# Attention phase: per-item destination-score table and lookup operands moved to bfloat16 as a three-part split, with the table fill shared between two engines

A Trainium2 kernel in raw Bass, reviewed for correctness before it was run.

## The reference

~~~python
import numpy as np
import jax
import jax.numpy as jnp
def _softmax(x, axis=-1):
    return jax.nn.softmax(x, axis=axis)
def _gelu(x):
    return jax.nn.gelu(x, approximate=True)
def _silu(x):
    return jax.nn.silu(x)
def _sigmoid(x):
    return jax.nn.sigmoid(x)
def _layernorm(x, axis=-1, eps=1e-05):
    m = jnp.mean(x, axis=axis, keepdims=True)
    v = jnp.var(x, axis=axis, keepdims=True)
    return (x - m) / jnp.sqrt(v + eps)
def _scatter_add(tgt, idx, src, axis=0):
    return tgt.at[idx].add(src)
def _segment_sum(src, seg, n):
    return jax.ops.segment_sum(src, seg, n)
kernel_name = 'mk_gnn_preln_d4_gnn_r8_4fb028'
def setup_inputs(seed: int=0):
    np.random.seed(seed)
    _w = jnp.asarray
    def _rec_inputs():
        import jax
        import jax.numpy as jnp
        _gk = jax.random.key(seed)
        x = -0.0002117 + 1 * jax.random.normal(jax.random.fold_in(_gk, 1), (6250, 256), jnp.float32)
        _s = jax.random.randint(jax.random.fold_in(_gk, 2), (50000,), 0, 6250, jnp.int32)
        _d = jax.random.randint(jax.random.fold_in(_gk, 3), (50000,), 0, 6250, jnp.int32)
        _loop = jnp.arange(6250, dtype=jnp.int32)
        src = jnp.concatenate([_s, _d, _loop])
        dst = jnp.concatenate([_d, _s, _loop])
        _o = jnp.argsort(dst, stable=True)
        src = src[_o]
        dst = dst[_o]
        edge_type_8 = jax.random.randint(jax.random.fold_in(_gk, 13), (106250,), 0, 8, jnp.int32)
        return (x, src, dst, edge_type_8)
    x, src, dst, edge_type_8 = _rec_inputs()
    def _L0_gnn_setup():
        import jax, jax.numpy as jnp
        import numpy as np
        N_NODES = 12500
        N_EDGES = 400000
        IN_FEATS = 256
        OUT_FEATS = 256
        key = jax.random.key(seed)
        k1, k2, k3, k4 = jax.random.split(key, 4)
        x = jax.random.normal(k1, (N_NODES, IN_FEATS), dtype=jnp.float32)
        edge_index = jax.random.randint(k2, (2, N_EDGES), 0, N_NODES, dtype=jnp.int64)
        bound = 1.0 / np.sqrt(2 * IN_FEATS)
        W = jax.random.uniform(k3, (OUT_FEATS, 2 * IN_FEATS), minval=-bound, maxval=bound, dtype=jnp.float32)
        b = jax.random.uniform(k4, (OUT_FEATS,), minval=-bound, maxval=bound, dtype=jnp.float32)
        return {'x': x, 'edge_index': edge_index, 'W': W, 'b': b}
    _L0_gnn_all = _L0_gnn_setup()
    _L0_gnn_in = {k: v for k, v in _L0_gnn_all.items() if k in ('W', 'b')}
    del _L0_gnn_all
    def _L1_gnn_setup():
        import jax, jax.numpy as jnp
        import numpy as np
        N, E, H, R = (6250, 100000, 256, 8)
        LN_EPS = 1e-05
        def _rgcn_layer(node_states, edge_index, edge_type_ids, W_rel, W_root, bias, ln_gamma, ln_beta):
            n, h = node_states.shape
            r = W_rel.shape[0]
            src, dst = (edge_index[0], edge_index[1])
            seg = dst * r + edge_type_ids
            msgs = node_states[src]
            sums = jax.ops.segment_sum(msgs, seg, num_segments=n * r).reshape(n, r, h)
            counts = jax.ops.segment_sum(jnp.ones((src.shape[0],), node_states.dtype), seg, num_segments=n * r).reshape(n, r, 1)
            mean = sums / jnp.maximum(counts, 1.0)
            agg = jnp.einsum('nrh,rho->no', mean, W_rel)
            conv = agg + node_states @ W_root + bias
            updated = jax.nn.gelu(conv, approximate=False)
            x = updated + node_states
            mu = jnp.mean(x, axis=-1, keepdims=True)
            var = jnp.mean(jnp.square(x - mu), axis=-1, keepdims=True)
            return ln_gamma * (x - mu) * jax.lax.rsqrt(var + LN_EPS) + ln_beta
        key = jax.random.key(seed)
        ks = jax.random.split(key, 6)
        node_states = jax.random.normal(ks[0], (N, H), dtype=jnp.float32)
        edge_index = jax.random.randint(ks[1], (2, E), 0, N, dtype=jnp.int64)
        edge_type_ids = jax.random.randint(ks[2], (E,), 0, R, dtype=jnp.int64)
        scale = 1.0 / np.sqrt(H)
        W_rel = jax.random.normal(ks[3], (R, H, H), dtype=jnp.float32) * scale
        W_root = jax.random.normal(ks[4], (H, H), dtype=jnp.float32) * scale
        bias = jnp.zeros((H,), dtype=jnp.float32)
        ln_gamma = jnp.ones((H,), dtype=jnp.float32)
        ln_beta = jnp.zeros((H,), dtype=jnp.float32)
        return {'node_states': node_states, 'edge_index': edge_index, 'edge_type_ids': edge_type_ids, 'W_rel': W_rel, 'W_root': W_root, 'bias': bias, 'ln_gamma': ln_gamma, 'ln_beta': ln_beta}
    _L1_gnn_all = _L1_gnn_setup()
    _L1_gnn_in = {k: v for k, v in _L1_gnn_all.items() if k in ('W_rel', 'W_root', 'bias', 'ln_gamma', 'ln_beta')}
    del _L1_gnn_all
    def _L2_gnn_setup():
        import jax, jax.numpy as jnp
        import numpy as np
        NEG = -1000.0
        SLOPE = 0.01
        N_NODES, N_EDGES, D_IN, D_OUT, N_HEADS = (12500, 200000, 256, 64, 4)
        key = jax.random.key(seed)
        k0, k1, k2, k3, k4 = jax.random.split(key, 5)
        h = jax.random.normal(k0, (N_NODES, D_IN), jnp.float32)
        src = jax.random.randint(k1, (N_EDGES,), 0, N_NODES)
        dst = jax.random.randint(k2, (N_EDGES,), 0, N_NODES)
        W = jax.random.normal(k3, (N_HEADS, D_IN, D_OUT), jnp.float32) / np.sqrt(D_IN)
        att = jax.random.normal(k4, (N_HEADS, 2 * D_OUT), jnp.float32) / np.sqrt(2.0 * D_OUT)
        return {'h': h, 'W': W, 'att': att, 'src': src, 'dst': dst}
    _L2_gnn_all = _L2_gnn_setup()
    _L2_gnn_in = {k: v for k, v in _L2_gnn_all.items() if k in ('W', 'att')}
    del _L2_gnn_all
    def _L3_gnn_setup():
        import jax, jax.numpy as jnp
        import numpy as np
        N = 6250
        E = 100000
        F = 256
        H = 256
        def prelu(z, a):
            return jnp.where(z > 0, z, a * z)
        key = jax.random.key(seed)
        ks = jax.random.split(key, 8)
        sf = 1.0 / np.sqrt(F)
        sh = 1.0 / np.sqrt(H)
        return {'x': jax.random.normal(ks[0], (N, F), jnp.float32), 'senders': jax.random.randint(ks[1], (E,), 0, N, jnp.int32), 'receivers': jax.random.randint(ks[2], (E,), 0, N, jnp.int32), 'W_pre': jax.random.normal(ks[3], (F, H), jnp.float32) * sf, 'b_pre': jnp.zeros((H,), jnp.float32), 'alpha_pre': jnp.full((H,), 0.25, jnp.float32), 'W_mp': jax.random.normal(ks[4], (H, H), jnp.float32) * sh, 'b_mp': jnp.zeros((H,), jnp.float32), 'alpha_mp': jnp.full((H,), 0.25, jnp.float32), 'W_post': jax.random.normal(ks[5], (H, F), jnp.float32) * sh, 'b_post': jnp.zeros((F,), jnp.float32)}
    _L3_gnn_all = _L3_gnn_setup()
    _L3_gnn_in = {k: v for k, v in _L3_gnn_all.items() if k in ('W_pre', 'b_pre', 'alpha_pre', 'W_mp', 'b_mp', 'alpha_mp', 'W_post', 'b_post')}
    del _L3_gnn_all
    return {'x': x, 'src': src, 'dst': dst, 'edge_type_8': edge_type_8, 'L0_gnn_W': _L0_gnn_in['W'], 'L0_gnn_b': _L0_gnn_in['b'], 'L1_gnn_W_rel': _L1_gnn_in['W_rel'], 'L1_gnn_W_root': _L1_gnn_in['W_root'], 'L1_gnn_bias': _L1_gnn_in['bias'], 'L1_gnn_ln_gamma': _L1_gnn_in['ln_gamma'], 'L1_gnn_ln_beta': _L1_gnn_in['ln_beta'], 'L2_gnn_W': _L2_gnn_in['W'], 'L2_gnn_att': _L2_gnn_in['att'], 'L3_gnn_W_pre': _L3_gnn_in['W_pre'], 'L3_gnn_b_pre': _L3_gnn_in['b_pre'], 'L3_gnn_alpha_pre': _L3_gnn_in['alpha_pre'], 'L3_gnn_W_mp': _L3_gnn_in['W_mp'], 'L3_gnn_b_mp': _L3_gnn_in['b_mp'], 'L3_gnn_alpha_mp': _L3_gnn_in['alpha_mp'], 'L3_gnn_W_post': _L3_gnn_in['W_post'], 'L3_gnn_b_post': _L3_gnn_in['b_post']}
def reference(x, src, dst, edge_type_8, L0_gnn_W, L0_gnn_b, L1_gnn_W_rel, L1_gnn_W_root, L1_gnn_bias, L1_gnn_ln_gamma, L1_gnn_ln_beta, L2_gnn_W, L2_gnn_att, L3_gnn_W_pre, L3_gnn_b_pre, L3_gnn_alpha_pre, L3_gnn_W_mp, L3_gnn_b_mp, L3_gnn_alpha_mp, L3_gnn_W_post, L3_gnn_b_post):
    import jax
    import jax.numpy as jnp
    def _L0_gnn_ref(x, edge_index, W, b):
        import jax, jax.numpy as jnp
        import numpy as np
        N_NODES = 12500
        N_EDGES = 400000
        IN_FEATS = 256
        OUT_FEATS = 256
        dst, src = (edge_index[0], edge_index[1])
        agg = jnp.zeros_like(x).at[dst].set(x[src])
        h = jnp.concatenate((x, agg), axis=-1)
        return h @ W.T + b
    def _L1_gnn_ref(node_states, edge_index, edge_type_ids, W_rel, W_root, bias, ln_gamma, ln_beta):
        import jax, jax.numpy as jnp
        import numpy as np
        N, E, H, R = (6250, 100000, 256, 8)
        LN_EPS = 1e-05
        def _rgcn_layer(node_states, edge_index, edge_type_ids, W_rel, W_root, bias, ln_gamma, ln_beta):
            n, h = node_states.shape
            r = W_rel.shape[0]
            src, dst = (edge_index[0], edge_index[1])
            seg = dst * r + edge_type_ids
            msgs = node_states[src]
            sums = jax.ops.segment_sum(msgs, seg, num_segments=n * r).reshape(n, r, h)
            counts = jax.ops.segment_sum(jnp.ones((src.shape[0],), node_states.dtype), seg, num_segments=n * r).reshape(n, r, 1)
            mean = sums / jnp.maximum(counts, 1.0)
            agg = jnp.einsum('nrh,rho->no', mean, W_rel)
            conv = agg + node_states @ W_root + bias
            updated = jax.nn.gelu(conv, approximate=False)
            x = updated + node_states
            mu = jnp.mean(x, axis=-1, keepdims=True)
            var = jnp.mean(jnp.square(x - mu), axis=-1, keepdims=True)
            return ln_gamma * (x - mu) * jax.lax.rsqrt(var + LN_EPS) + ln_beta
        return _rgcn_layer(node_states, edge_index, edge_type_ids, W_rel, W_root, bias, ln_gamma, ln_beta)
    def _L2_gnn_ref(h, W, att, src, dst):
        import jax, jax.numpy as jnp
        import numpy as np
        NEG = -1000.0
        SLOPE = 0.01
        N_NODES, N_EDGES, D_IN, D_OUT, N_HEADS = (12500, 200000, 256, 64, 4)
        N = h.shape[0]
        H, _, F = W.shape
        z = jnp.einsum('nd,hdf->nhf', h, W)
        a_src, a_dst = (att[:, :F], att[:, F:])
        es = jnp.einsum('nhf,hf->nh', z, a_src)
        ed = jnp.einsum('nhf,hf->nh', z, a_dst)
        e = jax.nn.leaky_relu(es[src] + ed[dst], SLOPE)
        e = jnp.where(e == 0.0, NEG, e)
        m = jax.ops.segment_max(e, dst, num_segments=N)
        m = jnp.where(jnp.isfinite(m), m, 0.0)
        ex = jnp.exp(e - m[dst])
        denom = jax.ops.segment_sum(ex, dst, num_segments=N)
        safe = jnp.where(denom[dst] > 0.0, denom[dst], 1.0)
        alpha = ex / safe
        out = jax.ops.segment_sum(alpha[:, :, None] * z[src], dst, num_segments=N)
        return out.reshape(N, H * F)
    def _L3_gnn_ref(x, senders, receivers, W_pre, b_pre, alpha_pre, W_mp, b_mp, alpha_mp, W_post, b_post):
        import jax, jax.numpy as jnp
        import numpy as np
        N = 6250
        E = 100000
        F = 256
        H = 256
        def prelu(z, a):
            return jnp.where(z > 0, z, a * z)
        n = x.shape[0]
        h = prelu(x @ W_pre + b_pre, alpha_pre)
        m = h @ W_mp + b_mp
        agg = jax.ops.segment_sum(m[senders], receivers, num_segments=n)
        h2 = prelu(agg, alpha_mp) + h
        return jax.nn.relu(h2 @ W_post + b_post)
    edge_index = jnp.stack([src, dst])
    h = jnp.maximum(_layernorm(x, axis=-1), 0.0)
    x = x + _L0_gnn_ref(h, edge_index, L0_gnn_W, L0_gnn_b)
    h = jnp.maximum(_layernorm(x, axis=-1), 0.0)
    x = x + _L1_gnn_ref(h, edge_index, edge_type_8, L1_gnn_W_rel, L1_gnn_W_root, L1_gnn_bias, L1_gnn_ln_gamma, L1_gnn_ln_beta)
    h = jnp.maximum(_layernorm(x, axis=-1), 0.0)
    x = x + _L2_gnn_ref(h, L2_gnn_W, L2_gnn_att, src, dst)
    h = jnp.maximum(_layernorm(x, axis=-1), 0.0)
    x = x + _L3_gnn_ref(h, src, dst, L3_gnn_W_pre, L3_gnn_b_pre, L3_gnn_alpha_pre, L3_gnn_W_mp, L3_gnn_b_mp, L3_gnn_alpha_mp, L3_gnn_W_post, L3_gnn_b_post)
    return x
_drawn_inputs = setup_inputs
def setup_inputs(seed=0):
    import zlib
    import numpy as np
    out = dict(_drawn_inputs(seed))
    spreads = {'L1_gnn_bias': (0.0, 0.278),
     'L1_gnn_ln_gamma': (1.0, 0.2),
     'L1_gnn_ln_beta': (0.0, 0.1),
     'L3_gnn_b_pre': (0.0, 0.1),
     'L3_gnn_alpha_pre': (0.25, 0.2),
     'L3_gnn_b_mp': (0.0, 0.1),
     'L3_gnn_alpha_mp': (0.25, 0.2),
     'L3_gnn_b_post': (0.0, 0.469)}
    factors = {'L2_gnn_att': 3.905}
    for name, (base, spread) in spreads.items():
        noise = np.random.default_rng([zlib.crc32(name.encode()), seed]).standard_normal(out[name].shape)
        drawn = base * np.exp(spread * noise) if base else spread * noise
        out[name] = jnp.asarray(drawn.astype(out[name].dtype))
    for name, factor in factors.items():
        out[name] = (out[name] * factor).astype(out[name].dtype)
    return out
~~~

## The kernel before

This version passed the check below.

Parts that the change does not touch are left out, as marked.

~~~python
import concourse.bass as bass
from concourse import mybir
from contextlib import ExitStack
FP32 = mybir.dt.float32
BF16 = mybir.dt.bfloat16
I32 = mybir.dt.int32
ALU = mybir.AluOpType
ACT = mybir.ActivationFunctionType
AX = mybir.AxisListType
N, D, E = 6250, 256, 106250
R, H, F = 8, 4, 64
P = 128
NT = 50
NP = NT * P
RT = 49
LAST = N - (RT - 1) * P
CH = -(-E // P)
EP = CH * P
CG = -(-CH // P)
FULLP = E // CH
REST = E - FULLP * CH
U = 16
ITEMS = -(-(CH + RT - 1) // U) * U
IG = -(-ITEMS // P)
LC, LCH = 125, 850
LG = -(-LCH // P)
LU = 25
LP = 9
NHI, NLO = 98, 64
PADDST = 8191.0
OOB = 60000.0
BIG = 1.0e30
EPS = 1e-5
# ... lines 34 to 44 left out
def build(nc, A, out):
    top = ExitStack()
    with top:
        def dram(name, shape, dt=FP32):
            return nc.dram_tensor(name, shape, dt).ap()
# ... lines 50 to 64 left out
        def sb(name, shape, dt=FP32, ctx=top):
            return ctx.enter_context(nc.sbuf_tensor(name, shape, dt))
        X = sb("X", [P, NT, D])
# ... lines 68 to 103 left out
class Phase:
# ... lines 105 to 112 left out
    def sb(self, name, shape, dt=FP32):
        return self.ctx.enter_context(self.nc.sbuf_tensor(f"{self.name}_{name}", shape, dt))
    def ps(self, name, shape, dt=FP32):
        return self.ctx.enter_context(self.nc.psum_tensor(f"{self.name}_{name}", shape, dt))
    def sem(self, name):
        self.sems.append(self.nc.alloc_semaphore(f"{self.name}_{name}"))
        return self.sems[-1]
def setup(env):
    nc, A = env["nc"], env["A"]
    X, ident, iota = env["X"], env["ident"], env["iota"]
    with Phase(nc, "su") as ph:
# ... lines 124 to 150 left out
        with nc.Block() as block:
# ... lines 152 to 264 left out
            def _(pe):
                pe.wait_ge(cs, 1)
                pe.wait_ge(cst, 6)
                pe.matmul(psb[:, :], ones[:, :], cnt[:, :], start=True, stop=True).then_inc(bs, 1)
                pe.wait_ge(its, 1)
                pe.wait_ge(pl, 2)
# ... lines 271 to 293 left out
def scan_flags(env, b, source):
# ... lines 295 to 299 left out
    with nc.Block() as block:
        @block.sync
        def _(sp):
            sp.wait_ge(fl, 2)
            row = lambda a: a.rearrange("(a f) -> a f", a=1)
            sp.dma_start(cur, dst.rearrange("(p f) -> p f", f=w)).then_inc(ld, 16)
            sp.dma_start(prv[0:1, 1:w], row(dst[0:w - 1])).then_inc(ld, 16)
            sp.dma_start(prv[1:P, :], dst[w - 1:n - 1].rearrange("(p f) -> p f", f=w)).then_inc(ld, 16)
            sp.dma_start(nxt[0:P - 1, :], dst[1:n - w + 1].rearrange("(p f) -> p f", f=w)).then_inc(ld, 16)
            sp.dma_start(nxt[P - 1:P, 0:w - 1], row(dst[n - w + 1:n])).then_inc(ld, 16)
            sp.wait_ge(ld, 80)
        @block.vector
# ... lines 312 to 321 left out
def seg_weights(env):
    nc = env["nc"]
    with Phase(nc, "sw") as ph:
# ... lines 325 to 328 left out
        with nc.Block() as block:
            @block.vector
            def _(v):
                chain = Chain(v, b["dve"], b["n"])
                v.wait_ge(loaded, 32)
                chain(v.scalar_tensor_tensor(out=tf, in0=sf, scalar=-float(R), in1=tf, op0=ALU.mult, op1=ALU.add))
                chain(v.memset(wsum, 0.0))
# ... lines 336 to 351 left out
            def _(sp):
                sp.dma_start(tf, scan_view(env["rel_d"])).then_inc(loaded, 16)
                sp.dma_start(sf, scan_view(env["src_d"])).then_inc(loaded, 16)
                sp.wait_ge(fin, 1)
                sp.dma_start(scan_view(env["wgt_d"]), eq).then_inc(put, 16)
# ... lines 357 to 407 left out
def items(env):
    nc = env["nc"]
    with Phase(nc, "it") as ph:
# ... lines 411 to 416 left out
        with nc.Block() as block:
            @block.sync
            def _(sp):
                sp.dma_start(cf[:, :], env["item_d"][0, :].rearrange("(g p) -> p g", p=P),
                             allow_slow_non_contiguous=True).then_inc(got, 16)
                sp.dma_start(tl[:, :], env["item_d"][1, :].rearrange("(g p) -> p g", p=P),
                             allow_slow_non_contiguous=True).then_inc(got, 16)
                sp.wait_ge(gat, 16 * 4 * IG)
                for k, (sem, target) in enumerate(((put, "item_gdst_d"), (put2, "item_ldst_d"))):
# ... lines 426 to 428 left out
                    sp.dma_start(env[target][0:full, :].rearrange("(g p) e -> p g e", p=P), rows[:, 0:IG - 1, 0, :])\
                        .then_inc(sem, 16)
                    sp.dma_start(env[target][full:ITEMS, :], rows[0:ITEMS - full, IG - 1, 0, :]).then_inc(sem, 16)
                sp.wait_ge(put2, 32)
            @block.gpsimd
# ... lines 434 to 442 left out
            def _(v):
# ... lines 444 to 449 left out
                for g in range(IG):
# ... lines 451 to 465 left out
                    chain(v.tensor_copy(env["item_rel"][:, s], pt[:, 2, :]))
                    v.tensor_copy(env["item_wgt"][:, s], pt[:, 3, :]).then_inc(cp, 1)
                v.wait_ge(cp, IG)
            @block.tensor
# ... lines 470 to 476 left out
def last_edges(env):
    nc, A = env["nc"], env["A"]
    with Phase(nc, "le") as ph:
# ... lines 480 to 502 left out
        with nc.Block() as block:
# ... lines 504 to 518 left out
            def _(v):
# ... lines 520 to 525 left out
                for g in range(LG):
                    v.wait_ge(tr, g + 1)
                    v.tensor_copy(ci[:, g * P:(g + 1) * P], pt[:, :]).then_inc(cp, 1)
                v.wait_ge(cp, LG)
                chain(v.tensor_scalar(tmpi[:, :], ci[:, :], 6, None, ALU.arith_shift_right))
# ... lines 531 to 535 left out
                def build(j, b):
                    wait(v, mm, j - 1)
                    for k in range(LU):
                        v.tensor_scalar(ohh[:, b, k, :], env["iota"][0:LC, 0:NHI], chi[:, bass.ds(j * LU + k, 1)],
                                        2.0 ** (8 * (k + 1) - 127), ALU.is_equal, ALU.mult).then_inc(hi_s, 1)
                    v.tensor_tensor(ohl[:, b, LP:LU, :],
                                    env["iota"][0:LC, 0:NLO].unsqueeze(1).to_broadcast([LC, LU - LP, NLO]),
                                    clo[:, bass.ds(j * LU + LP, LU - LP)].unsqueeze(2).to_broadcast([LC, LU - LP, NLO]),
                                    ALU.is_equal).then_inc(hi_s, 1)
                def merge(j, b):
                    c = Chain(v, lp, 5 * j)
# ... lines 547 to 583 left out
            def _(pool):
                pool.iota(env["node"][:, :], pattern=[[P, NT]], base=0, channel_multiplier=1,
                          allow_small_or_imprecise_dtypes=True).then_inc(io, 1)
                pool.wait_ge(cols, 1)
                def build(j, b):
# ... lines 589 to 593 left out
                    for k in range(LP):
                        pool.tensor_scalar(ohl[:, b, k, :], env["iota"][0:LC, 0:NLO], rlo[:, b, k:k + 1], None,
                                           ALU.is_equal).then_inc(lo_s, 1)
                build(0, 0)
                build(1, 1)
# ... lines 599 to 611 left out
            def _(pe):
                pe.wait_ge(cv, 1)
                for g in range(LG):
                    wait(pe, cp, g)
                    pe.transpose(pt[:, :], rf[:, g, :], env["ident"][:, :]).then_inc(tr, 1)
                def sums(j, b):
                    pe.wait_ge(hi_s, (LU + 1) * (j + 1))
# ... lines 619 to 629 left out
class Scales:
# ... lines 631 to 635 left out
    def dve(self, v):
# ... lines 637 to 643 left out
        v.scalar_tensor_tensor(out=self.var[:, :], in0=self.var[:, :], scalar=1.0 / D, in1=self.dif[:, :],
                               op0=ALU.mult, op1=ALU.add).then_inc(self.summed, 1)
        v.wait_ge(self.rooted, 1)
        c(v.reciprocal(rstd[:, :], self.std[:, :]))
# ... lines 648 to 650 left out
    def act(self, act):
        act.wait_ge(self.summed, 1)
        act.activation(self.std[:, :], self.var[:, :], ACT.Sqrt, bias=self.env["eps_c"][:, 0:1])\
            .then_inc(self.rooted, 1)
# ... lines 655 to 699 left out
class Dense:
    def __init__(self, env, name, width, kt=2, un=2):
# ... lines 702 to 707 left out
        self.rows_ready, self.transposed, self.copied, self.products, self.taken, self.mid_done, self.link = (
            ph.sem(n) for n in ("rows_ready", "transposed", "copied", "products", "taken", "mid_done", "link"))
    def turns(self, engine, step):
        un, n = self.un, NT // self.un
        def body(j, last=False):
# ... lines 713 to 739 left out
    def act(self, act, mid=None, pre=None):
# ... lines 741 to 746 left out
        def step(a, left):
# ... lines 748 to 750 left out
            wait(act, self.products, a.t - 1)
            act.copy(self.rowsT[:, a.u, :, :], self.psT[a.u][:, :, :]).then_inc(self.copied, 1)
            if mid and not a.first:
                do_mid(Tile(self.un, a.j, a.k - 1))
# ... lines 755 to 792 left out
GL = 5
# ... lines 794 to 803 left out
def tile_loads(d, sp, slots, sems, source):
# ... lines 805 to 810 left out
    with sp.Fori(1, NT // 2) as j:
        body(j)
def tile_stores(d, sp, parts):
    with sp.Fori(0, NT // 2) as j:
        for u in range(2):
# ... lines 816 to 899 left out
def layer1_tables(env):
    nc, A = env["nc"], env["A"]
    q = R // 2
    with Phase(nc, "t1") as ph:
# ... lines 904 to 913 left out
        with nc.Block() as block:
# ... lines 915 to 965 left out
            def _(act):
                def norm(t, u):
                    wait(act, trn, t - 1)
                    normed(env, act, flat(rows[:, u, :, :]), t).then_inc(ready, 1)
                def copy(t, u):
                    act.wait_ge(trn, t + 1)
                    wait(act, mm[1], t - 1)
                    act.copy(flat(rowsT[:, u, :, :]), psT[u][:, 0:2 * P]).then_inc(cpy, 1)
                def half(t):
                    act.wait_ge(mm[1], t + 1)
                    wait(act, st[1], 16 * t)
                    act.copy(o[:, 1, :], psO[1][:, :]).then_inc(out[1], 1)
                def body(j):
                    for u in range(2):
# ... lines 980 to 1131 left out
WZ = H * (F + 1)
WR = WZ + H
LW = P + 3
HS = H * U
NG = ITEMS // U
NA = 4
ALAG = 3
def item_links(env):
    nc = env["nc"]
    with Phase(nc, "lk") as ph:
# ... lines 1142 to 1146 left out
        with nc.Block() as block:
            @block.sync
            def _(sp):
                sp.wait_ge(filled, 1)
                sp.dma_start(d[:, 0:IG - 1, 1:P + 1], src[0:full, :].rearrange("(g p) e -> p g e", p=P)).then_inc(loaded, 16)
                sp.dma_start(d[0:ITEMS - full, IG - 1, 1:P + 1], src[full:ITEMS, :]).then_inc(loaded, 16)
                with nc.allow_non_contiguous_dma("one value per item"):
                    for g in range(IG):
                        a, b = max(g * P, 1), min(g * P + P, ITEMS)
                        sp.dma_start(d[a - g * P:b - g * P, g, 0:1], src[a - 1:b - 1, P - 1:P]).then_inc(loaded, 16)
                        b = min(g * P + P, ITEMS - 1)
                        sp.dma_start(d[0:b - g * P, g, P + 1:P + 2], src[g * P + 1:b + 1, 0:1]).then_inc(loaded, 16)
                sp.wait_ge(rdy, 2)
                sp.dma_start(env["link_d"][0:full, :].rearrange("(g p) e -> p g e", p=P), l[:, 0:IG - 1, :]).then_inc(put, 16)
                sp.dma_start(env["link_d"][full:ITEMS, :], l[0:ITEMS - full, IG - 1, :]).then_inc(put, 16)
                sp.wait_ge(put, 32)
            @block.vector
            def _(v):
                v.memset(d[:, :, :], -1.0).then_inc(filled, 1)
                v.wait_ge(loaded, 16 * (2 + 2 * IG))
                c = Chain(v, dv)
                links = l[:, :, 0:P + 1]
                c(v.tensor_tensor(links, d[:, :, 1:P + 2], d[:, :, 0:P + 1], ALU.is_equal))
                c(v.tensor_scalar(links, links, BIG, -BIG, ALU.mult, ALU.add))
                v.tensor_reduce(l[:, :, P + 1], l[:, :, 0:P], AX.X, ALU.min).then_inc(rdy, 1)
                v.tensor_reduce(l[:, :, P + 2], l[:, :, 1:P + 1], AX.X, ALU.min).then_inc(rdy, 1)
K_SCORE, K_SELECT, K_LOCAL, K_CARRY, K_MAX = 9, 10, 11, 12, 14
def more(g, n):
    return not (isinstance(g, int) and g >= NG - n)
def groups(engine, step):
    for g in range(3):
        step(g, g % 2, g // 2)
    with engine.Fori(1, (NG - 1) // 2 - 1) as j:
        step(2 * j + 1, 1, j)
        step(2 * j + 2, 0, j + 1)
    for g in range(NG - 2, NG):
        step(g, g % 2, g // 2)
def tile_tables(env, ph, edi, b):
    nc = env["nc"]
    W = H + 1
    half = ITEMS // 2
    oh, row, edT, pt, ps, pidx = (b[n] for n in ("oh", "row", "edT", "pt", "ps", "pidx"))
    loaded, iota_in, hot, turned, turned_in, summed, done = (ph.sem(n) for n in (
        "tiles_in", "iota_in", "one_hot", "ed_turned", "ed_in", "ed_items", "ed_copied"))
    with nc.Block() as block:
        @block.gpsimd
        def _(pool):
            pool.iota(pidx[:, :], pattern=[[0, 1]], base=0, channel_multiplier=1,
                      allow_small_or_imprecise_dtypes=True).then_inc(iota_in, 1)
        @block.sync
        def _(sp):
            sp.dma_start(row[:, 0:ITEMS], env["item_d"][1:2, 0:ITEMS].partition_broadcast(P)).then_inc(loaded, 16)
        @block.tensor
        def _(pe):
            for w in range(H):
                last = pe.transpose(pt[0:NT, w * P:(w + 1) * P], env["ed_sb"][:, w:NT * W:W], env["ident"][:, :])
            last.then_inc(turned, 1)
            pe.wait_ge(turned_in, 1)
            pe.wait_ge(hot, 1)
            for w in range(H):
                for a in range(2):
                    k = 2 * w + a
                    wait(pe, done, k - NA + 2 if k >= NA else 0)
                    pe.matmul(ps[k % NA][:, 0:half], edT[0:NT, w, 0:P], oh[0:NT, a * half:(a + 1) * half], start=True,
                              stop=True).then_inc(summed, 1)
        @block.vector
        def _(v):
            v.wait_ge(iota_in, 1)
            v.wait_ge(loaded, 16)
            v.tensor_scalar(oh[0:NT, 0:ITEMS], row[0:NT, 0:ITEMS], pidx[0:NT, 0:1], None, ALU.is_equal).then_inc(hot, 1)
            v.wait_ge(turned, 1)
            v.tensor_copy(edT[0:NT, :, 0:P], pt[0:NT, :].rearrange("p (w n) -> p w n", w=H)).then_inc(turned_in, 1)
            v.memset(edi[:, :, H], 1.0).then_inc(done, 1)
            for w in range(H):
                for a in range(2):
                    k = 2 * w + a
                    v.wait_ge(summed, k + 1)
                    v.tensor_copy(edi[:, a * half:(a + 1) * half, w], ps[k % NA][:, 0:half]).then_inc(done, 1)
            v.wait_ge(done, 2 * H + 1)
def attention(env):
    nc = env["nc"]
    target = env["agg_d"][1]
    W = H + 1
    with Phase(nc, "at") as ph:
        G = env["Hh"][:, :, :].rearrange("p t d -> p (t d)")[:, 0:2 * U * WR].rearrange("p (b k w) -> p b k w", b=2, k=U)
        r_idx = ph.sb("r_idx", [P, 2, U], I32)
        r_dst, r_keep = ph.sb("r_dst", [P, 2, U]), ph.sb("r_keep", [P, 2, U])
        drow, sel = ph.sb("drow", [P, 2, U * P]), ph.sb("sel", [P, U * P])
        pidx, oh = ph.sb("pidx", [P, 1]), ph.sb("oh", [P, 2])
        x, y, z = ph.sb("x", [P, U, H]), ph.sb("y", [P, U, H]), ph.sb("z", [P, U, H])
        pen = ph.sb("pen", [P, U])
        e = ph.sb("e", [P, H, U])
        lk = ph.sb("lk", [HS, 2, LW])
        ev, fw, bw, ex = (ph.sb(n, [HS, P]) for n in ("ev", "fw", "bw", "ex"))
        add_f, in_f, out_f, add_b, in_b, out_b = (ph.sb(n, [1, H, U + 1]) for n in (
            "add_f", "in_f", "out_f", "add_b", "in_b", "out_b"))
        enter = ph.sb("enter", [1, 2, H, U])
        cd = ph.sb("cd", [HS, 2])
        fd, fe, one = ph.sb("fd", [1, H]), ph.sb("fe", [1, H]), ph.sb("one", [1, P])
        noh, fac, accr = ph.sb("noh", [P, 1]), ph.sb("fac", [P, H]), ph.sb("accr", [P, WZ])
        r_ex = ph.sb("r_ex", [P, 2, H, U])
        tmp = ph.sb("tmp", [P, NA, P])
        S, gw, acc = ph.sb("S", [P, NA, P]), ph.sb("gw", [P, NA, WZ]), ph.sb("acc", [P, U, WZ])
        ps = [ph.ps(f"ps{i}", [P, 512]) for i in range(NA)]
        pd, pe_t, px, pm = (ph.ps(n, [P, 512]) for n in ("pd", "pe_t", "px", "pm"))
        ed = pd[:, 0:U * W].rearrange("p (k w) -> p k w", w=W)
        tots = pm[0:1, 0:4 * HS].rearrange("p (q h s) -> p q h s", q=4, h=H)
        back, facs = pm[0:HS, 4 * HS:4 * HS + 2], pm[:, 4 * HS + 4:4 * HS + 4 + H]
        (const, past, go, staged, cols, link, selected, looked, scored, turned, ev_in, local, tots_out, carried, packed,
         carries_in, carries_out, differ, factor, factors_in, shifted, exps, turned_back, ex_in, apart, built, scaled, products,
         added) = (ph.sem(n) for n in (
             "const", "past", "go", "staged", "columns", "link", "selected", "looked_up", "scored", "scores_turned",
             "scores_in", "local_scans", "totals_out", "carries", "packed", "carries_in", "carries_out", "difference", "factor",
             "factors_in", "shifted", "exps", "exps_turned", "exps_in", "distances", "selections", "scaled",
             "products", "added"))
        gs = [ph.sem(f"gathered{i}") for i in range(2)]
        rl = [ph.sem(f"rows_loaded{i}") for i in range(2)]
        st = [ph.sem(f"stored{k}") for k in range(U)]
        CN = 18
        edi = ph.sb("edi", [P, ITEMS, W])
        tile_tables(env, ph, edi, dict(oh=sel, row=drow[:, 0, :], edT=gw, pt=pm, ps=ps, pidx=pidx))
        with nc.Block() as block:
            @block.gpsimd
            def _(pool):
                lim = pool.to_reg(N - 1)
                pool.wait_ge(const, 9)
                def step(g, b, n):
                    for half in range(2):
                        pool.wait_ge(staged, 2 * g + half + 1)
                        pool.sem_inc(go, 1)
                        for k in range(half * U // 2, (half + 1) * U // 2):
                            pool.indirect_dma_start(out=G[:, b, k, :], out_offset=None, in_=env["z_t"][:, :],
                                                    in_offset=bass.IndirectOffsetOnAxis(ap=r_idx[:, b, k:k + 1], axis=0),
                                                    bounds_check=lim, oob_is_err=False).then_inc(gs[b], 16)
                groups(pool, step)
            @block.sync
            def _(sp):
                flat_dst = env["item_ldst_d"].rearrange("c e -> (c e)").rearrange("(a n) -> a n", a=1)
                def load(g, b):
                    sp.dma_start(drow[:, b, :], flat_dst[:, bass.ds(g * U * P, U * P)].partition_broadcast(P))\
                        .then_inc(rl[b], 16)
                    for h in range(H):
                        sp.dma_start(lk[h * U:(h + 1) * U, b, :], env["link_d"][bass.ds(g * U, U), :]).then_inc(rl[b], 16)
                def step(g, b, n):
                    if more(g, 2):
                        sp.wait_ge(shifted, g + 1)
                        load(g + 2, b)
                    for k in range(U):
                        i = U * g + k
                        row = sp.value_load(env["item_row"][0:1, bass.ds(i, 1)], min_val=0, max_val=NT - 1)
                        sp.wait_ge(added, i + 1)
                        sp.dma_start(target[bass.ds(row * P, P), :], acc[:, k, :], cond=row < RT).then_inc(st[k], 16)
                load(0, 0)
                load(1, 1)
                groups(sp, step)
                for k in range(U):
                    sp.wait_ge(st[k], 16 * NG)
            @block.scalar
            def _(act):
                def stage(g, b, half):
                    s = slice(half * U // 2, (half + 1) * U // 2)
                    act.copy(r_idx[:, b, s], env["item_src"][:, bass.ds(g * U + half * U // 2, U // 2)]).then_inc(staged, 1)
                def distance(i, k, b):
                    wait(act, built, i - NA + 1)
                    act.activation(tmp[:, k % NA, :], env["iota"][:, :], ACT.Abs, bias=r_dst[:, b, k:k + 1],
                                   scale=-1.0).then_inc(apart, 1)
                def select(i, k):
                    act.wait_ge(apart, i + 1)
                    wait(act, products, i - NA + 1)
                    act.activation(S[:, k % NA, :], tmp[:, k % NA, :], ACT.Relu, bias=env["one_c"][:, 0:1],
                                   scale=-1.0).then_inc(built, 1)
                def scores_in(g):
                    act.wait_ge(turned, g + 1)
                    act.copy(ev[:, :], pe_t[0:HS, 0:P]).then_inc(ev_in, 1)
                def exponentials(g, b):
                    act.wait_ge(differ, g + 1)
# ... lines 1323 to 1325 left out
                    act.wait_ge(turned_back, g + 1)
                    act.copy(flat(r_ex[:, b, :, :]), px[:, 0:HS]).then_inc(ex_in, 1)
                def step(g, b, n):
                    i = U * g
                    wait(act, added, i - U)
                    act.copy(r_dst[:, b, :], env["item_dst"][:, bass.ds(i, U)]).then_inc(cols, 1)
                    act.copy(r_keep[:, b, :], env["item_keep"][:, bass.ds(i, U)]).then_inc(cols, 1)
                    act.wait_ge(cols, 2 * g + 2)
                    distance(i, 0, b)
# ... lines 1335 to 1342 left out
                            scores_in(g + 1)
                    if more(g, 1):
                        exponentials(g + 1, 1 - b)
                    if more(g, 2):
                        act.wait_ge(scaled, i + U)
                        stage(g + 2, b, 1)
                act.wait_ge(const, 9)
                for g in range(2):
                    for half in range(2):
                        stage(g, g, half)
                scores_in(0)
                exponentials(0, 0)
                groups(act, step)
            @block.vector
            def _(v):
                for a, value in ((G, 0.0), (acc[:, U - 1, :], 0.0), (add_f[:, :, :], -4 * BIG), (add_b[:, :, :], -4 * BIG),
                                 (in_f[:, :, :], -BIG), (in_b[:, :, :], -BIG), (out_f[:, :, :], -BIG), (one[:, :], 1.0),
                                 (env["one_c"][:, :], 1.0)):
                    v.memset(a, value).then_inc(const, 1)
                v.wait_ge(const, 9)
                def select(g, b, n):
                    v.wait_ge(rl[b], 16 * (H + 1) * (n + 1))
                    wait(v, looked, g)
                    v.tensor_scalar(sel[:, :], drow[:, b, :], pidx[:, 0:1], None, ALU.is_equal).then_inc(selected, 1)
                    v.tensor_scalar(oh[:, b:b + 1], drow[:, b, 0:1], pidx[:, 0:1], None, ALU.is_equal)\
                        .then_inc(selected, 1)
                def scale(i, k, b):
                    wait(v, products, i - NA + 1)
                    return v.tensor_tensor(gw[:, k % NA, :].rearrange("p (h f) -> p h f", h=H),
                                           G[:, b, k, 0:WZ].rearrange("p (h f) -> p h f", h=H),
                                           r_ex[:, b, :, k:k + 1].to_broadcast([P, H, F + 1]), ALU.mult)\
                        .then_inc(scaled, 1)
                def add(i, k, b, g):
                    v.wait_ge(products, i + 1)
                    wait(v, added, i)
                    wait(v, st[k], 16 * g)
                    before = acc[:, k - 1, :] if k else accr[:, :]
                    v.scalar_tensor_tensor(out=acc[:, k, :], in0=before, scalar=r_keep[:, b, k:k + 1],
                                           in1=ps[k % NA][:, 0:WZ], op0=ALU.mult, op1=ALU.add).then_inc(added, 1)
                C_LOCAL, C_CARRY, C_MAX, C_REBASE = 5, 6, 11, 15
                def score(g, b, n):
                    c = Chain(v, link, CN * g)
                    v.wait_ge(gs[b], 16 * U * (n + 1))
                    v.wait_ge(looked, g + 1)
                    c(v.tensor_tensor(x[:, :, :], ed[:, :, 0:H], G[:, b, :, WZ:WR], ALU.add))
                    c(v.tensor_scalar(pen[:, :], ed[:, :, H], BIG, -BIG, ALU.mult, ALU.add))
                    xf = flat(x[:, :, :])
                    c(v.scalar_tensor_tensor(out=flat(y[:, :, :]), in0=xf, scalar=0.01, in1=xf, op0=ALU.mult,
                                             op1=ALU.max))
                    c(v.tensor_scalar(z[:, :, :], y[:, :, :], 0.0, -1000.0, ALU.is_equal, ALU.mult))
                    c(v.tensor_tensor(z[:, :, :], z[:, :, :], pen[:, :].unsqueeze(2).to_broadcast([P, U, H]), ALU.add))
                    v.tensor_tensor(e[:, :, :].rearrange("p h s -> p s h"), y[:, :, :], z[:, :, :], ALU.add)\
                        .then_inc(scored, 1)
                    assert c.n == C_LOCAL
                def local_scans(g, b):
                    c = Chain(v, link, CN * g + C_LOCAL)
                    v.wait_ge(ev_in, g + 1)
                    v.tensor_tensor_scan(fw[:, :], lk[:, b, 0:P], ev[:, :], -BIG, ALU.add, ALU.max).then_inc(local, 1)
                    v.tensor_tensor_scan(bw[:, ::-1], lk[:, b, P:0:-1], ev[:, ::-1], -BIG, ALU.add, ALU.max)\
                        .then_inc(local, 1)
                    c(v.tensor_copy(in_f[:, :, 0], out_f[:, :, U]))
                    assert c.n == C_CARRY - C_LOCAL
                def carries(g):
                    c = Chain(v, link, CN * g + C_CARRY)
                    v.wait_ge(tots_out, g + 1)
                    c(v.tensor_copy(in_f[:, :, 1:U + 1], tots[:, 0, :, :]))
                    c(v.tensor_copy(add_f[:, :, 1:U + 1], tots[:, 1, :, :]))
                    c(v.tensor_copy(in_b[:, :, 0:U], tots[:, 2, :, :]))
                    c(v.tensor_copy(add_b[:, :, 0:U], tots[:, 3, :, :]))
                    row = lambda a: a[:, :, :].rearrange("p h s -> p (h s)")
                    v.tensor_tensor_scan(row(out_f), row(add_f), row(in_f), -BIG, ALU.add, ALU.max).then_inc(carried, 1)
                    v.tensor_tensor_scan(row(out_b)[:, ::-1], row(add_b)[:, ::-1], row(in_b)[:, ::-1], -BIG,
                                         ALU.add, ALU.max).then_inc(carried, 1)
                    v.wait_ge(carried, 2 * g + 2)
                    v.tensor_copy(enter[:, 0, :, :], out_f[:, :, 0:U]).then_inc(packed, 1)
                    v.tensor_copy(enter[:, 1, :, :], out_b[:, :, 1:U + 1]).then_inc(packed, 1)
                    c(v.tensor_tensor(fd[:, :], in_f[:, :, 0], out_b[:, :, 0], ALU.subtract))
                    v.tensor_scalar(fd[:, :], fd[:, :], 0.0, None, ALU.min).then_inc(differ, 1)
                    assert c.n == C_MAX - C_CARRY
                def maxima(g, b):
                    c = Chain(v, link, CN * g + C_MAX)
                    v.wait_ge(carries_in, g + 1)
                    c(v.tensor_copy(cd[:, :], back))
                    v.sem_inc(carries_out, 1)
                    c(v.tensor_tensor_scan(fw[:, :], lk[:, b, 0:P], ev[:, :], cd[:, 0:1], ALU.add, ALU.max))
                    c(v.tensor_tensor_scan(bw[:, ::-1], lk[:, b, P:0:-1], ev[:, ::-1], cd[:, 1:2], ALU.add, ALU.max))
                    c(v.tensor_tensor(fw[:, :], fw[:, :], bw[:, :], ALU.max))
                    v.tensor_tensor(ex[:, :], ev[:, :], fw[:, :], ALU.subtract).then_inc(shifted, 1)
                    assert c.n == C_REBASE - C_MAX
                def rebase(g, b):
# ... lines 1433 to 1473 left out
            def _(pe):
# ... lines 1475 to 1484 left out
                def turn(g):
                    pe.wait_ge(scored, g + 1)
                    pe.sem_inc(past, 1)
                    pe.transpose(pe_t[0:HS, 0:P], flat(e[:, :, :]), ident[:, :]).then_inc(turned, 1)
                def totals(g, b):
                    pe.wait_ge(local, 2 * g + 2)
# ... lines 1491 to 1501 left out
                def exponentials(g):
                    pe.wait_ge(factor, g + 1)
                    pe.wait_ge(carries_out, g + 1)
                    pe.matmul(facs, one[:, :], fe[:, :], start=True, stop=True).then_inc(factors_in, 1)
                    pe.wait_ge(exps, g + 1)
                    pe.sem_inc(past, 1)
                    pe.transpose(px[:, 0:HS], ex[:, :], ident[0:HS, 0:HS]).then_inc(turned_back, 1)
                def step(g, b, n):
                    for k in range(U):
                        i = U * g + k
                        pe.wait_ge(built, i + 1)
                        pe.wait_ge(scaled, i + 1)
                        wait(pe, added, i - NA + 1)
                        pe.matmul(ps[k % NA][:, 0:WZ], S[:, k % NA, :], gw[:, k % NA, :], start=True, stop=True)\
                            .then_inc(products, 1)
# ... lines 1517 to 1536 left out
LAG = 4
NS = 8
def aggregate(env, name, layer, table, W, limit, idx, weight):
# ... lines 1540 to 1542 left out
    with Phase(nc, name) as ph:
        G = ph.sb("G", [P, U, W])
        S = ph.sb("S", [P, NS, P])
# ... lines 1546 to 1555 left out
        HU = U // 2
        with nc.Block() as block:
# ... lines 1558 to 1571 left out
            def _(act):
                def body(j):
                    for half in range(2):
# ... lines 1575 to 1581 left out
                        if per_head:
                            act.copy(r_ex[:, :, a:b], ex_columns(env)[:, :, s])
                        act.copy(r_idx[:, a:b], idx[:, s]).then_inc(staged, 1)
                body(0)
                with act.Fori(1, ITEMS // U) as j:
                    body(j)
            @block.vector
            def _(v):
                v.memset(acc[:, U - 1, :], 0.0).then_inc(cleared, 1)
                v.wait_ge(cleared, 2)
                def select(i, k, j):
# ... lines 1593 to 1600 left out
                    if weight == "wgt":
                        v.tensor_scalar(S[:, k % NS, :], env["iota"][:, :], r_dst[:, k:k + 1], r_wgt[:, k:k + 1],
                                        ALU.is_equal, ALU.mult).then_inc(built, 1)
                    else:
                        v.tensor_scalar(S[:, k % NS, :], env["iota"][:, :], r_dst[:, k:k + 1], None,
                                        ALU.is_equal).then_inc(built, 1)
                def add(i, k, h):
                    v.wait_ge(products, i + 1)
                    wait(v, added, i)
                    wait(v, st[k], 16 * h)
                    v.scalar_tensor_tensor(out=acc[:, k, :], in0=acc[:, (k - 1) % U, :], scalar=r_keep[:, k:k + 1],
                                           in1=ps[k % NS][:, :], op0=ALU.mult, op1=ALU.add).then_inc(added, 1)
                def body(j):
                    for k in range(U):
# ... lines 1615 to 1625 left out
            def _(pe):
                n = 2 if per_head else 1
                def body(j):
                    for k in range(U):
# ... lines 1630 to 1634 left out
                        pe.matmul(ps[k % NS][:, :], S[:, k % NS, :], gw[:, k % NS, :] if per_head else G[:, k, :],
                                  start=True, stop=True).then_inc(products, 1)
                body(0)
                with pe.Fori(1, ITEMS // U) as j:
                    body(j)
            @block.sync
            def _(sp):
                with sp.Fori(0, ITEMS // U) as j:
                    for k in range(U):
                        i = U * j + k
                        row = sp.value_load(env["item_row"][0:1, bass.ds(i, 1)], min_val=0, max_val=NT - 1)
                        sp.wait_ge(added, i + 1)
                        sp.dma_start(target[bass.ds(row * P, P), :], acc[:, k, :], cond=row < RT).then_inc(st[k], 16)
                for k in range(U):
                    sp.wait_ge(st[k], 16 * ITEMS // U)
def add_attention(env):
    nc, X = env["nc"], env["X"]
    W = H * (F + 1)
    with Phase(nc, "aa") as ph:
# ... lines 1654 to 1658 left out
        with nc.Block() as block:
            @block.sync
            def _(sp):
                def load(n, b):
                    wait(sp, link, 8 * (n - 2) + 7)
                    sp.dma_start(g[:, b, :, :], env["agg_d"][1][bass.ds(n * GL * P, GL * P), :]
                                 .rearrange("(t p) d -> p t d", p=P)).then_inc(got[b], 16)
# ... lines 1666 to 1671 left out
            def _(v):
                with v.Fori(0, NT // (2 * GL)) as j:
                    for b in range(2):
# ... lines 1675 to 1681 left out
                        for h in range(H):
                            v.tensor_tensor(o[:, :, h * F:(h + 1) * F], gh[:, :, h, 0:F],
                                            rec[:, :, h:h + 1].to_broadcast([P, GL, F]), ALU.mult).then_inc(link, 1)
                        v.wait_ge(link, 8 * n + 7)
                        xg = X[:, bass.ds(GL * n, GL), :]
                        v.tensor_tensor(xg, xg, o[:, :, :], ALU.add).then_inc(link, 1)
                        v.wait_ge(link, 8 * n + 8)
                        v.sem_inc(turn, 1)
                        for k in range(GL):
# ... lines 1691 to 1801 left out
_INS = ['x', 'src', 'dst', 'edge_type_8', 'L0_gnn_W', 'L0_gnn_b', 'L1_gnn_W_rel', 'L1_gnn_W_root', 'L1_gnn_bias',
        'L1_gnn_ln_gamma', 'L1_gnn_ln_beta', 'L2_gnn_W', 'L2_gnn_att', 'L3_gnn_W_pre', 'L3_gnn_b_pre',
        'L3_gnn_alpha_pre', 'L3_gnn_W_mp', 'L3_gnn_b_mp', 'L3_gnn_alpha_mp', 'L3_gnn_W_post', 'L3_gnn_b_post']
def kernel(**inputs):
# ... lines 1806 to 1811 left out
    for name in _INS:
        a = _np.ascontiguousarray(inputs[name])
        arrays[f"in_{name}"] = a
        args[name] = nc.dram_tensor(f"in_{name}", a.shape, _mybir.dt.from_np(a.dtype), kind="ExternalInput").ap()
    out = nc.dram_tensor("out_x", (N, D), _mybir.dt.float32, kind="ExternalOutput").ap()
# ... lines 1817 to 1820 left out
~~~

## The change

The destination-score table `edi` and the one-hot selector `sel` become bfloat16, so the lookup matmuls avoid fp32 operands. To keep fp32 accuracy, each score is split into three bfloat16 parts whose sum gives the value back. The parts sit in columns `0:3*H` of `edi`, with the membership flag in column `3*H`. `score` adds the three looked-up parts before using them, and VectorE and ScalarE each evacuate half of the table.

~~~diff
--- before.py
+++ after.py
@@ -1184,11 +1184,18 @@
 def tile_tables(env, ph, edi, b):
     nc = env["nc"]
     W = H + 1
     half = ITEMS // 2
-    oh, row, edT, pt, ps, pidx = (b[n] for n in ("oh", "row", "edT", "pt", "ps", "pidx"))
-    loaded, iota_in, hot, turned, turned_in, summed, done = (ph.sem(n) for n in (
-        "tiles_in", "iota_in", "one_hot", "ed_turned", "ed_in", "ed_items", "ed_copied"))
+    row, edT, parts, pt, ps, pidx = (b[n] for n in ("row", "edT", "parts", "pt", "ps", "pidx"))
+    oh = ph.sb("oh_tiles", [P, ITEMS], BF16)
+    loaded, iota_in, hot, turned, split, link, summed, one = (ph.sem(n) for n in (
+        "tiles_in", "iota_in", "one_hot", "ed_turned", "ed_split", "split_link", "ed_items", "ones_in"))
+    done = [ph.sem(f"ed_copied{i}") for i in range(2)]
+    def copies(engine, copy, a):
+        for w in range(3 * H):
+            engine.wait_ge(summed, 2 * w + a + 1)
+            copy(edi[:, a * half:(a + 1) * half, w], ps[(2 * w + a) % NA][:, 0:half]).then_inc(done[a], 1)
+        engine.wait_ge(done[a], 3 * H)
     with nc.Block() as block:
         @block.gpsimd
         def _(pool):
             pool.iota(pidx[:, :], pattern=[[0, 1]], base=0, channel_multiplier=1,
@@ -1200,39 +1207,44 @@
         def _(pe):
             for w in range(H):
                 last = pe.transpose(pt[0:NT, w * P:(w + 1) * P], env["ed_sb"][:, w:NT * W:W], env["ident"][:, :])
             last.then_inc(turned, 1)
-            pe.wait_ge(turned_in, 1)
+            pe.wait_ge(split, 1)
             pe.wait_ge(hot, 1)
-            for w in range(H):
+            for w in range(3 * H):
                 for a in range(2):
-                    k = 2 * w + a
-                    wait(pe, done, k - NA + 2 if k >= NA else 0)
-                    pe.matmul(ps[k % NA][:, 0:half], edT[0:NT, w, 0:P], oh[0:NT, a * half:(a + 1) * half], start=True,
-                              stop=True).then_inc(summed, 1)
+                    wait(pe, done[a], w - 1)
+                    pe.matmul(ps[(2 * w + a) % NA][:, 0:half], parts[0:NT, w * P:(w + 1) * P],
+                              oh[0:NT, a * half:(a + 1) * half], start=True, stop=True).then_inc(summed, 1)
         @block.vector
         def _(v):
+            c = Chain(v, link)
+            v.memset(edi[:, :, 3 * H], 1.0).then_inc(one, 1)
             v.wait_ge(iota_in, 1)
             v.wait_ge(loaded, 16)
-            v.tensor_scalar(oh[0:NT, 0:ITEMS], row[0:NT, 0:ITEMS], pidx[0:NT, 0:1], None, ALU.is_equal).then_inc(hot, 1)
+            v.tensor_scalar(oh[0:NT, :], row[0:NT, 0:ITEMS], pidx[0:NT, 0:1], None, ALU.is_equal).then_inc(hot, 1)
             v.wait_ge(turned, 1)
-            v.tensor_copy(edT[0:NT, :, 0:P], pt[0:NT, :].rearrange("p (w n) -> p w n", w=H)).then_inc(turned_in, 1)
-            v.memset(edi[:, :, H], 1.0).then_inc(done, 1)
-            for w in range(H):
-                for a in range(2):
-                    k = 2 * w + a
-                    v.wait_ge(summed, k + 1)
-                    v.tensor_copy(edi[:, a * half:(a + 1) * half, w], ps[k % NA][:, 0:half]).then_inc(done, 1)
-            v.wait_ge(done, 2 * H + 1)
+            rest = edT[0:NT, :, 0:P]
+            part = lambda q: parts[0:NT, q * H * P:(q + 1) * H * P].rearrange("p (w n) -> p w n", w=H)
+            c(v.tensor_copy(rest, pt[0:NT, :].rearrange("p (w n) -> p w n", w=H)))
+            for q in range(2):
+                c(v.tensor_copy(part(q), rest))
+                c(v.tensor_tensor(rest, rest, part(q), ALU.subtract))
+            v.tensor_copy(part(2), rest).then_inc(split, 1)
+            v.wait_ge(one, 1)
+            copies(v, v.tensor_copy, 0)
+        @block.scalar
+        def _(act):
+            copies(act, act.copy, 1)
 def attention(env):
     nc = env["nc"]
     target = env["agg_d"][1]
-    W = H + 1
+    W = 3 * H + 1
     with Phase(nc, "at") as ph:
         G = env["Hh"][:, :, :].rearrange("p t d -> p (t d)")[:, 0:2 * U * WR].rearrange("p (b k w) -> p b k w", b=2, k=U)
         r_idx = ph.sb("r_idx", [P, 2, U], I32)
         r_dst, r_keep = ph.sb("r_dst", [P, 2, U]), ph.sb("r_keep", [P, 2, U])
-        drow, sel = ph.sb("drow", [P, 2, U * P]), ph.sb("sel", [P, U * P])
+        drow, sel = ph.sb("drow", [P, 2, U * P]), ph.sb("sel", [P, U * P], BF16)
         pidx, oh = ph.sb("pidx", [P, 1]), ph.sb("oh", [P, 2])
         x, y, z = ph.sb("x", [P, U, H]), ph.sb("y", [P, U, H]), ph.sb("z", [P, U, H])
         pen = ph.sb("pen", [P, U])
         e = ph.sb("e", [P, H, U])
@@ -1261,11 +1273,11 @@
              "products", "added"))
         gs = [ph.sem(f"gathered{i}") for i in range(2)]
         rl = [ph.sem(f"rows_loaded{i}") for i in range(2)]
         st = [ph.sem(f"stored{k}") for k in range(U)]
-        CN = 18
-        edi = ph.sb("edi", [P, ITEMS, W])
-        tile_tables(env, ph, edi, dict(oh=sel, row=drow[:, 0, :], edT=gw, pt=pm, ps=ps, pidx=pidx))
+        CN = 21
+        edi = ph.sb("edi", [P, ITEMS, W], BF16)
+        tile_tables(env, ph, edi, dict(row=drow[:, 0, :], edT=gw, parts=sel, pt=pm, ps=ps, pidx=pidx))
         with nc.Block() as block:
             @block.gpsimd
             def _(pool):
                 lim = pool.to_reg(N - 1)
@@ -1378,15 +1390,18 @@
                     wait(v, st[k], 16 * g)
                     before = acc[:, k - 1, :] if k else accr[:, :]
                     v.scalar_tensor_tensor(out=acc[:, k, :], in0=before, scalar=r_keep[:, b, k:k + 1],
                                            in1=ps[k % NA][:, 0:WZ], op0=ALU.mult, op1=ALU.add).then_inc(added, 1)
-                C_LOCAL, C_CARRY, C_MAX, C_REBASE = 5, 6, 11, 15
+                C_LOCAL, C_CARRY, C_MAX, C_REBASE = 8, 9, 14, 18
                 def score(g, b, n):
                     c = Chain(v, link, CN * g)
                     v.wait_ge(gs[b], 16 * U * (n + 1))
                     v.wait_ge(looked, g + 1)
-                    c(v.tensor_tensor(x[:, :, :], ed[:, :, 0:H], G[:, b, :, WZ:WR], ALU.add))
-                    c(v.tensor_scalar(pen[:, :], ed[:, :, H], BIG, -BIG, ALU.mult, ALU.add))
+                    c(v.tensor_copy(y[:, :, :], ed[:, :, 0:H]))
+                    c(v.tensor_tensor(y[:, :, :], y[:, :, :], ed[:, :, H:2 * H], ALU.add))
+                    c(v.tensor_tensor(y[:, :, :], y[:, :, :], ed[:, :, 2 * H:3 * H], ALU.add))
+                    c(v.tensor_tensor(x[:, :, :], y[:, :, :], G[:, b, :, WZ:WR], ALU.add))
+                    c(v.tensor_scalar(pen[:, :], ed[:, :, 3 * H], BIG, -BIG, ALU.mult, ALU.add))
                     xf = flat(x[:, :, :])
                     c(v.scalar_tensor_tensor(out=flat(y[:, :, :]), in0=xf, scalar=0.01, in1=xf, op0=ALU.mult,
                                              op1=ALU.max))
                     c(v.tensor_scalar(z[:, :, :], y[:, :, :], 0.0, -1000.0, ALU.is_equal, ALU.mult))
~~~

## The check

The check is the build for the chip, then a run in the instruction-level simulator with its race detector on. The run must end, and the outputs must be finite and agree with the reference within bounds. The ways it can end:

A. it passes
B. a data race: two accesses to the same memory (SBUF, PSUM or DRAM) that nothing orders, a PSUM bank conflict among them
C. a semaphore race: a wait that different increments can meet, or an increment or clear that is not ordered with a wait and can change what the wait sees
D. deadlock or hang: instructions wait on each other for ever, whether the build finds the cycle, the simulator stops, or the run times out
E. NaN or inf turns up in an output or on the way
F. wrong values: finite, but they differ from the reference by more than the check allows
G. a read of memory that was never written or still holds another tile's data, or an access out of bounds
H. the build refuses the kernel: no space, an operand or instruction that the hardware rules do not allow, or a check of the builder such as low-precision accumulation
I. the chip stops the program with an error

## The review, before the run

Constants: CH = 831, ITEMS = 880, half = 440, NG = 55, and the new W in `attention` is 13.

**Table fill: PSUM banks.** The matmul for (w, a) writes bank `(2 * w + a) % NA`. Half 0 uses banks 0 and 2, which only VectorE reads. Half 1 uses banks 1 and 3, which only ScalarE reads. A bank returns after two values of w. `wait(pe, done[a], w - 1)` demands that copies 0 to w-2 of that half are finished, which is exactly the needed count. One output is 440 fp32, or 1760 bytes, inside a 2 KiB bank.

**Table fill: semaphores.** `summed` rises 24 times in PE order, and the readers wait for `2 * w + a + 1`. Each `done[a]` has one incrementing engine and ends at 12, matching `engine.wait_ge(done[a], 3 * H)`. PE waits only on copies of earlier matmuls, so there is no cycle.

**Split operands.** `parts` is `sel`, 2048 bfloat16 columns, of which 12*128 = 1536 are used. Each copy and subtract goes through `c(...)`, and the last copy raises `split`, for which PE waits. Column block `q * H + head` matches the `0:H`, `H:2 * H`, `2 * H:3 * H` slices in `score`. Only rows 0 to 49 of `parts` and `oh` are read, and all of them are written. `oh` has its own tile because `sel` is now taken.

**Two engines writing `edi`.** VectorE fills items 0 to 439 and ScalarE 440 to 879. The boundary is byte 11440, so these ranges are disjoint. The memset of column 12 interleaves with ScalarE's columns but shares no element. It is also VectorE's first instruction, ahead of the work that raises `split`, and `one` is waited before the block ends. A detector working on bounding boxes might object, but `item_links` already issues interleaved DMA writes into `d` and passed.

**Chain counts.** `score` now has copy, add, add, x, pen, y, z, z: 8 chained operations, so C_LOCAL = 8. Then +1 gives 9, +5 gives 14 and +4 gives 18. The rebase part keeps its three (15 to 18 before, 18 to 21 now), so CN = 21 fits.

**`y` as scratch.** The first operation of `score` now writes `y`, which the previous group's unchained `e` operation read. That operation raises `scored`, PE turns the scores, ScalarE raises `ev_in`, and `local_scans` waits on it before the next `score`. Within the group every step is chained.

**The `pd` bank.** The fifth operation is now the last read of `ed`, where it used to be the second. The lookup code is not shown. `turn` waits for `scored`, and K_SCORE = 9 precedes K_SELECT = 10, so selection of the next group follows the chained reads. `U * W` = 208 columns fit one bank.

**Operand rules.** The Trainium skill's PSUM page allows a VectorE instruction one tensor input from PSUM. The code copies the first part into `y` and then adds one PSUM slice at a time. Items start at multiples of 26 bytes, which the element-alignment rule permits for bfloat16. Both lookup operands changed dtype together.

**Numerics.** Three 8-bit significands with exact residuals cover fp32's 24 bits. One-hot products and the PSUM-to-bfloat16 copies are exact, and hi + mid + lo restores the score. The flag 1.0 is exact, so `pen` is unchanged.

**Space.** `edi` goes from 17600 to 22880 bytes per partition, `oh_tiles` adds 1760, and `sel` drops from 8192 to 4096: a net 2944 bytes. The attention tiles come to about 79 KB. With `X`, `Hh` (taken as fp32 of the same size) and the item arrays, the estimate is about 206 KB, against roughly 213 KB usable by the Trainium skill's SBUF page. Three more semaphores bring the phase to 59.

The least trusted place is SBUF headroom, because part of the persistent allocation is not shown. Next is the hidden lookup's ordering on `pd`.

Chances: A 86%, B 4%, C 1%, D 1%, E 1%, F 2%, G 1%, H 4%, I 0%.

Forecast: A.

## The result

The version passed the check.

## Which parts matter

Each of these was run through the same check:

- the change without its part at lines 1229 to 1229 (from `W = H + 1`) of the kernel before: was refused by the build ("IndexError: index 12 for dimension 2 is out of range [0, 5) for [128, 880, 5]. Note bass does not support negative indexing. /   line 97, in build: attention(env) /   line 1279, in attention: tile_tables(env, ph, edi, dict(row=drow[:, 0, :], edT=gw, parts=sel, pt=pm, ps=ps, pidx=pidx))")

## Why

**Bank reuse in the table fill.** PE writes `ps[(2 * w + a) % NA]`, so half 0 uses banks 0 and 2 and half 1 uses banks 1 and 3. The matmul for (w, a) needs the copy for (w-2, a) finished, which is that half's copy number w-1. `wait(pe, done[a], w - 1)` asks for exactly that count.

One `done` raised by both engines, waited for by its total, could have broken it. Before matmul (w, 0), VectorE can have made w copies while ScalarE has made only w-2. Their sum of 2w-2 would satisfy a shared count, although PE's next half-1 matmul needs w-1 ScalarE copies. Splitting `done` gives each wait a single incrementer. This variant was not run.

**Readers of the fill.** `summed` rises on PE in program order, and `copies` waits for `2 * w + a + 1`, the position of matmul (w, a). The two engines write disjoint item ranges of `edi`, 0 to 439 and 440 to 879. The memset of column 12 touches no element that either copy writes.

**Table width.** The one run with a part left out concerns this. With `W = H + 1` in `attention`, the build stops with "index 12 for dimension 2 is out of range [0, 5) for [128, 880, 5]". Index 12 is `3 * H`, the flag column written by `v.memset(edi[:, :, 3 * H], 1.0)`. The message also confirms ITEMS = 880. `tile_tables` keeps its own `W = H + 1`, because `ed_sb` is still read with that stride. The two widths must differ.

**The split keeps the value.** The first part is the score rounded to bfloat16. `c(v.tensor_tensor(rest, rest, part(q), ALU.subtract))` leaves an exact fp32 residual, and two rounds of it leave at most 8 significant bits for `part(2)`. The one-hot product selects a single value, so the bfloat16 copy into `edi` rounds nothing further. Dropping the third part would leave about 16 bits of the score; whether the check would notice was not run.

**Recombination.** `score` copies the first slice of `ed` to `y`, then adds one PSUM slice per instruction. Adding two slices of `ed` in one VectorE instruction would have given it two PSUM inputs, which the hardware rules do not support. Not run.

**Chain numbering.** `score` gains three chained steps, so the four offsets and `CN` each rise by three. Each printed `assert c.n == ...` compares an interval with the actual count at build. A `CN` left at 18, unless a check among the lines left out refused it, would make the next group's base too low, so its waits could be met by the previous group's increments. Not run.

**What the evidence does not settle.** ScalarE fills half 1 of `edi` and alone waits for `done[1]` to reach 12. PE's last wait on it is for 10. VectorE's last wait on `summed` is for 23 of 24, so it may leave while the last half-1 matmul still reads `parts`, which is `sel`. The next block reads `edi` and rewrites `sel`. The printed lines show no semaphore that carries ScalarE's completion to PE before its first lookup, or that matmul's completion to VectorE before its first selection. The pass under the race detector implies that something orders them, such as a join at the end of `nc.Block()` or a line left out. The printed SP code points to the block boundary: `load(0, 0)` rewrites `drow`, which VectorE reads as `row`, with no printed wait between in either version, and both passed. The `pd` bank's ordering against the next lookup also rests partly on lines left out.

## On a chip

The simulator pass leaves open how the chip handles VectorE and ScalarE reading `ps` at the same time; the Trainium skill's PSUM page supports it, since two engines on different banks ran clean there. `edi` also has 26-byte items in which 2-byte elements written by the two engines can share a 4-byte word of SBUF; nothing shown tests that case on silicon. The speed of the new form is likewise untested by anything shown.

## The review in hindsight

The forecast was right. The deciding steps were the bank count ("demands that copies 0 to w-2 of that half are finished, which is exactly the needed count"), the chain recount to 8, 9, 14, 18 and 21, and the three-part exactness argument. The build of the passing version also settled that the tiles fit, which the review had named as the least trusted place.

One question went unasked, though the step itself was not wrong. The review says each `done[a]` "ends at 12, matching `engine.wait_ge(done[a], 3 * H)`" and treats the fill as closed. That line makes each engine wait only for its own copies. Before the change VectorE made every copy, so its later `selected` increments could also vouch for the table. Now half 1 is ScalarE's, and the reader in the next block is PE. The same holds for `sel`, which VectorE rewrites after itself waiting for only 23 of 24 matmuls. The review did not ask what carries these completions across the block boundary. Comparing who waits with who reads or rewrites next would have raised the question.

## What to carry to other kernels

When a fill is shared between two engines, give each its own completion semaphore and recompute the producer's wait per engine, since a shared count can be met by the wrong one. Then check what carries each engine's last write to the reader in the next block; a wait on the writing engine alone does not show it. When a table gains columns, separate the width of the old source from the width of the new table: here the new table given the old width was refused at build. A value split over several PSUM slices must be summed with at most one PSUM input per VectorE instruction.
